# A change to a kernel

A Trainium2 kernel in raw Bass. Each change is traced through the code before it is run; then its result is given, and at the end why.

## The inputs

From the reference program:

~~~python
kernel_name = 'mk_xattn_ffn_d1_seqx_r4_75c39f'
~~~

The reference program's inputs, by name, type and shape:

~~~text
x: float32 [8, 256, 512]
ctx_2048: float32 [8, 256, 512]
L0_xattn_theta_w: float32 [128, 256]
L0_xattn_theta_b: float32 [128]
L0_xattn_phi_w: float32 [128, 256]
L0_xattn_phi_b: float32 [128]
L0_xattn_g_w: float32 [128, 256]
L0_xattn_g_b: float32 [128]
L0_xattn_ln_gamma: float32 [128, 512]
L0_xattn_ln_beta: float32 [128, 512]
L0_xattn_out_w: float32 [256, 128]
L0_xattn_out_b: float32 [256]
L0_ffn_gate_w: float32 [32, 512]
L0_ffn_w_gate: float32 [32, 512, 192]
L0_ffn_w_up: float32 [32, 512, 192]
L0_ffn_w_down: float32 [32, 192, 512]
~~~

## The kernel

This version passes the check below. Parts that the changes do not touch are left out, as marked.

~~~python
from contextlib import ExitStack
import concourse.bass as bass
from concourse import mybir
F32 = mybir.dt.float32
ALU = mybir.AluOpType
ACT = mybir.ActivationFunctionType
AX_X = mybir.AxisListType.X
P = 128
EPS = 1e-5
TOPK = 8
LOWEST = -3.0e38
F32R = mybir.dt.float32r
BF16 = mybir.dt.bfloat16
I32 = mybir.dt.int32
def build(nc, x, ctx2, proj_w, theta_b, phi_b, g_b, gamma, beta, out_w, out_b,
          gate_w, w_gate_up, w_down, out):
    NB, D, T = x.shape
    L = out_w.shape[0]
    E, HC, _, I = w_gate_up.shape
    H, I = HC * P, I // 2
    U = D // P
    NG = NB * U
    TC = T // P
    I2 = I - P
    VARH_AFTER = 2
    WARM, WARM_OUT, WARM_FIRST = 20, 10, (28, 38, 10)
    SHARED = 3
    FILL, FILL_LAST = (3, 2), (2, 4)
    LATE = 6, 6
    assert L == P and H == T
    TOK = NB * D
    REGION = P + TOK
    NT = TOK * TOPK // P + E
    RW = H + E + 1
    LEAST = TOK * TOPK // P
    SLOTS = 8
    G = 32
    LOADS, BLOCKS = HC + 1, 16
    EARLY, ROW_BITS = 2 * SLOTS + 2, 17
    assert TOPK == SLOTS and G * HC == P
    NTX = NT + SLOTS
    SPARE = E * REGION
    assert SPARE < 1 << ROW_BITS
    GU, DN, GH = HC * 2 * I, 2 * H, HC * I
# ... lines 45 to 47 left out
    with ExitStack() as es:
        def sb(name, shape, dt=F32):
            return es.enter_context(nc.sbuf_tensor(name, shape, dt))
        def sem(name):
            return es.enter_context(nc.semaphore(name))
        bank = [es.enter_context(nc.psum_tensor(f"bank{i}", [P, 512], F32)) for i in range(8)]
        THETA, PHI, GPROJ, ATT = 4, 5, 6, 7
        OUTP, OUTP_LAST = (PHI, THETA), (PHI, 1)
        x_all = sb("x_all", [P, NG, T])
        ctx_all = sb("ctx_all", [P, NG, T])
# ... lines 58 to 60 left out
        mean_mat = sb("mean_mat", [P, P])
        projT = sb("projT", [P, 3, U, L])
        outT = sb("outT", [P, D])
        gateT = sb("gateT", [P, HC, E])
        th_b = sb("th_b", [P, 1])
        ph_b = sb("ph_b", [P, 1])
        gb_row = sb("gb_row", [P, L])
        o_b = sb("o_b", [P, U])
        gam = sb("gam", [P, T])
        bet = sb("bet", [P, T])
        eps = sb("eps", [P, 1])
        act_table = sb("act_table", [P, 2])
        xn1 = sb("xn1", [P, U, T])
        bn1 = sb("bn1", [P, U, 6])
        mv1 = sb("mv1", [P, U, 2])
        thX = sb("thX", [P, T])
        phX = sb("phX", [P, T])
        gX = sb("gX", [P, TC, L])
        nmax = sb("nmax", [P, TC])
        esum = sb("esum", [P, TC])
        erec = sb("erec", [P, TC])
        prob = sb("prob", [P, TC, T])
        probT = sb("probT", [P, TC, T])
        last_rows = prob[:].rearrange("p a t -> p (a t)")[:, 0:U * RW].rearrange("p (u w) -> p u w", u=U)
        y_sb = ctx_all[:, 0:4, :]
        xg = x_all[:, 0:4, :]
        xb = x_all[:, SLOTS:SLOTS + 2, :]
        xw_rows = x_all[:, SLOTS + 2:SLOTS + 4, :].rearrange("p a f -> p (a f)")[:, 0:BLOCKS * (E + 1)]
        xw = xw_rows.rearrange("p (s w) -> p s w", s=BLOCKS)
        sil = probT[:, 0:2, 0:I]
        act = probT[:, 2:4, 0:I]
        bnO = sb("bnO", [P, 6])
        mvO = sb("mvO", [P, 2])
        mu = sb("mu", [P, 1])
        dmu = sb("dmu", [P, 1])
        vO = sb("vO", [P, 1])
        rstdh = sb("rstdh", [P, 1])
        hA = sb("hA", [P, T])
        hB = sb("hB", [P, T])
        hR = sb("hR", [P, T])
        owner, tile_in = (hA[0:1, i * NTX:(i + 1) * NTX] for i in range(2))
        row_f, gu_due = (hB[0:1, i * NTX:(i + 1) * NTX] for i in range(2))
        column_need = hB[0:1, 3 * NTX - EARLY:3 * NTX]
        raw_due, turn_cmp = xn1[0:1, 0, 0:NTX], hB[0:1, 2 * NTX:2 * NTX + NT // 4 + 1]
        is_first, in_range, down_due = (hR[0:1, i * NTX:(i + 1) * NTX] for i in range(3))
        xn2 = sb("xn2", [P, U, T])
        xn2_kept = sb("xn2_kept", [P, U, RW])
        late_rows = sb("late_rows", [P, U, RW])
        bn2 = sb("bn2", [P, U, 6])
# ... lines 110 to 182 left out
        x_sorted = nc.dram_tensor("x_sorted", [SPARE + P, RW], F32, kind="Internal").ap()
# ... lines 184 to 196 left out
        S = {n: sem(n) for n in names}
        xg_loaded = [sem(f"xg_loaded{i}") for i in range(4)]
        last_scattered = [sem(f"last_scattered{k}") for k in range(TOPK)]
        added = [sem(f"added{i}") for i in range(4)]
        block = es.enter_context(nc.Block())
        def is_last(b):
            return type(b) is int and b == NB - 1
        def sorted_rows(b):
            if type(b) is int and b >= NB - 2:
                return (late_rows, late_slots) if b == NB - 2 else (last_rows, last_slots)
            return xn2_kept, slots
        def has_own_rows(b):
            return type(b) is int and b >= NB - 2
        def wait(eng, name, value):
            if type(value) is not int or value > 0:
                eng.wait_ge(S[name], value)
        def wait_apart(eng, passed, *waits):
            for on, value in waits:
                if type(value) is not int or value > 0:
                    eng.wait_ge(on, value)
                    eng.sem_inc(S[passed], 1)
        def run_steps(eng, step):
            step(-1, False, False, False, True, True)
            step(0, False, False, True, True, True)
            step(1, False, True, True, True, True)
            with eng.Fori(2, NB - 2) as b:
                step(b, True, True, True, True, True)
            step(NB - 2, True, True, True, True, False)
            step(NB - 1, True, True, True, False, False)
            step(NB, True, True, False, False, False)
            step(NB + 1, True, False, False, False, False)
# ... lines 228 to 242 left out
        def run_quarters(eng, turns, step):
            for k in range(SLOTS):
                step(k // 4, k % 4)
            with eng.Fori(SLOTS // 4, LEAST // 4) as q:
                for k in range(4):
                    step(q, k)
            with eng.Fori(LEAST // 4, NT // 4) as q:
                with eng.If(q < turns):
                    for k in range(4):
                        step(q, k)
        def quarter(eight, k):
            return 2 * eight + k // 4
        def is_before(eight, k, first):
            return type(eight) is int and SLOTS * eight + k < first
        def tile_is_before(q, k, first):
            return type(q) is int and 4 * q + k < first
        def load_x_part(eng, rows, i, groups):
            for g in groups:
                eng.dma_start(xg[G * g:G * g + G, i, :].rearrange("t (b f) -> t b f", b=HC),
                              rows[:, g * P:(g + 1) * P].rearrange("(b t) f -> t b f", t=G)).then_inc(xg_loaded[i], 16)
        def load_xw(eng, rows, i, block):
            eng.dma_start(xw[:, bass.ds(block, 1), :].rearrange("p a w -> p (a w)"), rows[:, H:RW]).then_inc(xg_loaded[i], 16)
        def early_row(eng, k, passed, row_reg, code_reg, column_reg, need_reg):
            eng.reg_load(code_reg, early_code[0:1, k:k + 1])
            eng.reg_alu(column_reg, code_reg, ROW_BITS, ALU.logical_shift_right)
            eng.reg_alu(need_reg, column_reg, 1, ALU.max)
            eng.reg_alu(row_reg, code_reg, (1 << ROW_BITS) - 1, ALU.bitwise_and)
            wait_apart(eng, passed, (S["columns_done"], eng.snap(need_reg, min_val=1, max_val=TOPK)))
            return eng.snap(row_reg, min_val=0, max_val=SPARE)
        def load_turns(eng):
            return eng.value_load(n_turns[0:1, 0:1], min_val=LEAST // 4, max_val=NT // 4)
        def load_last_turn(eng):
            return eng.value_load(n_turns[0:1, 1:2], min_val=LEAST // 4 - 1, max_val=NT // 4 - 1)
        def column_count(k):
            return 16 * (U + sum(k < late for late in LATE))
        def wait_added(eng, passed):
            eng.wait_ge(S["tables_ready"], 1)
            turns = load_turns(eng)
            wait_apart(eng, passed, *((added[i], 16 * turns) for i in range(4)))
        def gu_half(w, h):
            return w[:].rearrange("p (s a) k -> p s (a k)", s=2)[:, bass.ds(h, 1), :]
        def read_bits(eng, to, code, shift, mask, hi):
            eng.reg_alu(to, code, shift, ALU.logical_shift_right)
            if mask:
                eng.reg_alu(to, to, mask, ALU.bitwise_and)
            return eng.snap(to, min_val=0, max_val=hi)
        def load_gu_raw(eng, e, s):
            eng.dma_start(gu_half(gu_raw, s).rearrange("p a (c i) -> p (a c) i", c=HC),
                          w_gate_up[bass.ds(e, 1), :, :, :].rearrange("a c p i -> p (a c) i")).then_inc(S["gu_raw_loaded"], 16)
        def load_down_raw(eng, e, s):
            eng.dma_start(down_raw[:, bass.ds(s, 1), :].rearrange("p a (c h) -> p (a c) h", h=H),
                          w_down[bass.ds(e, 1), :, :, :].rearrange("a c p h -> p (a c) h")).then_inc(S["down_raw_loaded"], 16)
        @block.sync
        def _(sp):
            def load_x(b):
                sp.dma_start(x_all[:, bass.ds(U * b, U), :], x_v[:, bass.ds(U * b, U), :]).then_inc(S["batch_loaded"], 16)
            def load_ctx(b):
                sp.dma_start(ctx_all[:, bass.ds(U * b, U), :], ctx_v[:, bass.ds(U * b, U), :]).then_inc(S["batch_loaded"], 16)
            def load_batch(b):
                load_x(b)
                load_ctx(b)
            def store_rows(b):
                wait_apart(sp, "sp_passed", (S["x2_done"], U * b + U))
                sp.dma_start(out_v[:, bass.ds(U * b, U), :], x_all[:, bass.ds(U * b, U), :]).then_inc(S["rows_stored"], 16)
            for u in range(U):
                sp.dma_start(x_all[:, u, :], x_v[:, u, :]).then_inc(S[f"first_x{u}"], 16)
            for u in range(U):
                sp.dma_start(ctx_all[:, u, :], ctx_v[:, u, :]).then_inc(S["first_ctx"], 16)
            load_x(1)
            sp.wait_ge(S["first_ctx"], 32)
# ... lines 313 to 341 left out
            def load_early(e):
                sp.wait_ge(S["gu_ready"], 2 * (e - 1))
                sp.wait_ge(S["gu_raw_loaded"], 16 * e)
                load_gu_raw(sp, e, e % 2)
                sp.wait_ge(S["down_ready"], e - 1)
                sp.wait_ge(S["down_raw_loaded"], 16 * e)
                load_down_raw(sp, e, e % 2)
# ... lines 349 to 358 left out
            for u in range(U):
                sp.wait_ge(S[f"scattered{u}"], 16 * (TOPK * (NB - 1) - LATE[u]))
            row_reg = sp.alloc_register("x_row")
            code_reg = sp.alloc_register("early_code")
            column_reg, need_reg = (sp.alloc_register(n) for n in ("column", "columns_needed"))
            def read_row(eight, k):
                if is_before(eight, k, 1) or not is_before(eight, k, EARLY):
                    sp.reg_load(row_reg, x_row[0:1, bass.ds(SLOTS * eight + k, 1)])
                else:
                    return early_row(sp, k, "sp_passed", row_reg, code_reg, column_reg, need_reg)
                return sp.snap(row_reg, min_val=0, max_val=SPARE)
            def load_tile(eight, k):
                i = k % 4
                row = read_row(eight, k)
                if not is_before(eight, k, 4):
                    sp.wait_ge(S["xT_ready"], SLOTS * eight + k - 3)
                rows = x_sorted[bass.ds(row, P), :]
                if is_before(eight, k, SHARED):
                    load_x_part(sp, rows, i, range(HC // 2))
                    if k:
                        load_xw(sp, rows, i, k)
                    return
                load_x_part(sp, rows, i, range(HC))
                block = k % BLOCKS if type(eight) is int else SLOTS * sp.snap((eight + k // SLOTS) & 1, min_val=0, max_val=1) + k % SLOTS
                load_xw(sp, rows, i, block)
            sp.wait_ge(last_scattered[TOPK - 1], column_count(TOPK - 1))
            load_tile(0, 0)
            sp.wait_ge(S["early_ready"], 1)
            for k in range(1, EARLY):
                load_tile(0, k)
            for k in range(TOPK):
                sp.wait_ge(last_scattered[k], column_count(k))
            sp.wait_ge(S["tables_ready"], 1)
            turns = load_turns(sp)
            with sp.Fori(EARLY // SLOTS, NT // SLOTS) as eight:
                with sp.If(2 * eight < turns):
                    for k in range(2, 6):
                        load_tile(eight, k)
                with sp.If(2 * eight + 1 < turns):
                    for k in range(6, 10):
                        load_tile(eight, k)
            wait_added(sp, "sp_passed")
        @block.gpsimd
        def _(pool):
            pool.memset(ident[:], 0.0).then_inc(S["const_zero"], 1)
            pool.memset(mean_mat[:], 1.0 / P).then_inc(S["const_ready"], 1)
            pool.memset(eps[:], EPS).then_inc(S["const_ready"], 1)
            pool.wait_ge(S["const_zero"], 1)
            pool.affine_select(out=ident[:], in_=ident[:], compare_op=ALU.not_equal, fill=1.0, base=0,
# ... lines 408 to 430 left out
            def scatter_column(rows, to, u, k, done):
                pool.indirect_dma_start(out=x_sorted, out_offset=bass.IndirectOffsetOnAxis(ap=to[:, u, k:k + 1], axis=0),
                                        in_=rows[:, u, :], in_offset=None).then_inc(done, 16)
            def scatter(b, u, lo, hi):
                if lo == 0:
                    wait_apart(pool, "pool_passed", (S[f"slots_ready{u}"], b + 1), (S[f"xn2_kept{u}"], b + 1))
                for k in range(lo, hi):
                    scatter_column(xn2_kept, slots, u, k, S[f"scattered{u}"])
            def step(b, old, prev, cur, nxt, nxt2):
                if old:
                    scatter(b - 2, 0, 0, TOPK)
                    scatter(b - 2, 1, 0, TOPK)
# ... lines 443 to 446 left out
            for u in range(U):
                wait_apart(pool, "pool_passed", (S[f"slots_ready{u}"], NB - 1), (S["xn2_ready"], U * (NB - 2) + u + 1))
                for k in reversed(range(LATE[u], TOPK)):
                    scatter_column(late_rows, late_slots, u, k, S[f"scattered{u}"])
            def scatter_last(k):
                for u in range(U):
                    if k < LATE[u]:
                        scatter_column(late_rows, late_slots, u, k, last_scattered[k])
                for u in range(U):
                    if k == TOPK - 1:
                        wait_apart(pool, "pool_passed", (S[f"slots_ready{u}"], NB), (S["xn2_ready"], U * (NB - 1) + u + 1))
                    scatter_column(last_rows, last_slots, u, k, last_scattered[k])
            def column_landed(k):
                wait_apart(pool, "columns_done", (last_scattered[k], column_count(k)))
            for k in reversed(range(1, TOPK)):
                scatter_last(k)
                if k < TOPK - 2:
                    column_landed(k + 2)
            pool.wait_ge(S["tables_ready"], 1)
            pool.wait_ge(S["rows_stored"], 16 * (NB + 1))
            first_reg = pool.alloc_register("first")
            def add_tile(sixteen, k):
                j, i, q = BLOCKS * sixteen + k, k % 4, BLOCKS // 4 * sixteen + k // 4
                pool.reg_load(first_reg, first_tile[0:1, bass.ds(j, 1)])
                with pool.If(pool.snap(first_reg, min_val=0, max_val=1) > 0):
                    wait_apart(pool, "pool_passed", *((added[n], 16 * q + 16 * (n < i)) for n in range(4)))
                wait_apart(pool, "pool_passed", (S["y_evac"], j + 1))
                pool.indirect_dma_start(out=out, out_offset=bass.IndirectOffsetOnAxis(ap=xw[:, k, E:E + 1].bitcast(I32), axis=0),
                                        in_=y_sb[:, i, :], in_offset=None, compute_op=ALU.add).then_inc(added[i], 16)
            turns = load_turns(pool)
            add_tile(0, 0)
            column_landed(2)
            add_tile(0, 1)
            scatter_last(0)
            column_landed(1)
            add_tile(0, 2)
            column_landed(0)
            for k in range(3, BLOCKS):
                add_tile(0, k)
            with pool.Fori(1, NT // BLOCKS) as sixteen:
                for n in range(BLOCKS // 4):
                    with pool.If(BLOCKS // 4 * sixteen + n < turns):
                        for k in range(4 * n, 4 * n + 4):
                            add_tile(sixteen, k)
        @block.scalar
        def _(act_e):
            act_e.dma_start(projT[:, 0, :, :].rearrange("p u l -> p (u l)"), proj_w[0]).then_inc(S["proj_loaded"], 16)
            act_e.dma_start(projT[:, 1:3, :, :].rearrange("p k u l -> p k (u l)"), proj_w[1:3].rearrange("k p w -> p k w")).then_inc(S["proj_loaded"], 16)
            act_e.dma_start(th_b[:], theta_b.rearrange("(l a) -> l a", a=1)).then_inc(S["vec_loaded"], 16)
            act_e.dma_start(ph_b[:], phi_b.rearrange("(l a) -> l a", a=1)).then_inc(S["vec_loaded"], 16)
            act_e.dma_start(gb_row[:], g_b.rearrange("(a l) -> a l", a=1).to_broadcast([P, L])).then_inc(S["vec_loaded"], 16)
            act_e.wait_ge(S["const_ready"], 7)
            act_e.preload_act_table_set("natural_log_exp_and_others")
            act_e.activation(act_table[:, 0:1], eps[:], ACT.Exp)
            def evac_theta(b):
                act_e.wait_ge(S["theta_done"], b + 1)
                act_e.activation(thX[:], bank[THETA][:], ACT.Identity, bias=th_b[:]).then_inc(S["theta_ready"], 1)
            def guess_rstd(n, lo, hi, *ready):
                for name, count in ready:
                    act_e.wait_ge(S[name], count)
                act_e.activation(ln12[:, lo:hi], var12[:, lo:hi], ACT.Ln).then_inc(S["ln_done"], 1)
                act_e.wait_ge(S["ln_done"], n)
                act_e.activation(guess12[:, lo:hi], ln12[:, lo:hi], ACT.Exp, scale=-0.5).then_inc(S["guess_ready"], 1)
            def guess_rstdh(n):
                act_e.wait_ge(S["varh_ready"], n)
                act_e.activation(lnh[:], varh[:], ACT.Ln).then_inc(S["lnh_done"], 1)
                act_e.wait_ge(S["lnh_done"], n)
                act_e.activation(guessh[:], lnh[:], ACT.Exp, scale=-0.5).then_inc(S["guessh_ready"], 1)
            def relu(n):
                act_e.wait_ge(S["hB_ready"], n)
                wait(act_e, "outp_done", U * n - U)
                act_e.activation(hR[:], hB[:], ACT.Relu).then_inc(S["h_ready"], 1)
            def keep_rows(b, u):
                wait(act_e, f"scattered{u}", 16 * TOPK * b)
                act_e.activation(xn2_kept[:, u, 0:H], xn2[:, u, :], ACT.Copy).then_inc(S[f"xn2_kept{u}"], 1)
            def split_first_hi(e):
                act_e.wait_ge(S["gu_raw_loaded"], 16 * (e + 1))
                act_e.activation(gu_half(gu_hi, e), gu_half(gu_raw, e), ACT.Copy).then_inc(S["gu_hi_ready"], 2)
                act_e.wait_ge(S["down_raw_loaded"], 16 * (e + 1))
                act_e.activation(down_hi[:, e, :], down_raw[:, e, :], ACT.Copy).then_inc(S["down_hi_ready"], 1)
            def step(b, old, prev, cur, nxt, nxt2):
                if cur:
# ... lines 529 to 561 left out
                if cur:
                    if prev:
                        act_e.wait_ge(S["pv_done"], b)
                    for s in range(TC):
                        act_e.wait_ge(S["pt_done"], TC * b + s + 1)
                        act_e.activation(probT[:, s, :], bank[s if is_last(b) else s % 2][:], ACT.Copy).then_inc(S["pt_copied"], 1)
                    if is_last(b):
                        keep_rows(b - 2, 1)
# ... lines 570 to 577 left out
                if prev:
                    for u in range(U):
                        act_e.wait_ge(S["xnT_done"], U * b - U + u + 1)
                        wait(act_e, "logits_done", U * b - U)
                        act_e.activation(xnTb[:, u, :, :], bank[2 + u][:].rearrange("p (c t) -> p c t", c=HC), ACT.Copy).then_inc(S["xnT_ready"], 1)
                    if not old:
                        split_first_hi(1)
# ... lines 585 to 597 left out
            def load_shared(k):
                if k == 0:
                    act_e.reg_load(row_reg, x_row[0:1, 0:1])
                    row = act_e.snap(row_reg, min_val=0, max_val=SPARE)
                else:
                    row = early_row(act_e, k, "act_passed", row_reg, code_reg, column_reg, need_reg)
                rows = x_sorted[bass.ds(row, P), :]
                load_x_part(act_e, rows, k, range(HC // 2, HC))
                if k == 0:
                    load_xw(act_e, rows, k, k)
# ... lines 608 to 624 left out
            def read_due(j):
                act_e.reg_load(due_reg, act_due[0:1, bass.ds(j, 1)])
            def split_gu_hi(gu_due, level=0):
                done = act_e.snap(gu_done_reg, min_val=4, max_val=2 * E)
                with act_e.If(done < gu_due):
                    wait_apart(act_e, "act_passed", (S["gu_raw_loaded"], 8 * (done & 126) + 16))
                    piece = act_e.snap(done & 3, min_val=0, max_val=3)
                    act_e.activation(gu_hi[:, bass.ds(piece, 1), :], gu_raw[:, bass.ds(piece, 1), :], ACT.Copy).then_inc(S["gu_hi_ready"], 1)
                    act_e.reg_alu(gu_done_reg, gu_done_reg, 1, ALU.add)
                    if not level:
                        split_gu_hi(gu_due, 1)
            def split_down_hi(down_due, j):
                done = act_e.snap(down_done_reg, min_val=2, max_val=E)
                with act_e.If(done < down_due):
                    wait_apart(act_e, "act_passed", (S["down_raw_loaded"], 16 * done + 16), (S["y_done"], j - 1))
                    h = act_e.snap(done & 1, min_val=0, max_val=1)
                    act_e.activation(down_hi[:, bass.ds(h, 1), :], down_raw[:, bass.ds(h, 1), :], ACT.Copy).then_inc(S["down_hi_ready"], 1)
                    act_e.reg_alu(down_done_reg, down_done_reg, 1, ALU.add)
            def load_coming_gu(is_first):
                with act_e.If(is_first > 0):
                    e = act_e.snap(gu_raw_reg, min_val=4, max_val=E - 1)
                    wait_apart(act_e, "act_passed", (S["gu_ready"], 2 * e - 2), (S["gu_raw_loaded"], 16 * e))
                    load_gu_raw(act_e, e, act_e.snap(e & 1, min_val=0, max_val=1))
                    act_e.reg_alu(gu_raw_reg, gu_raw_reg, 1, ALU.add)
            def load_coming_down(due):
                with act_e.If(act_e.snap(down_raw_reg, min_val=4, max_val=E) < due):
                    e = act_e.snap(down_raw_reg, min_val=4, max_val=E - 1)
                    wait_apart(act_e, "act_passed", (S["down_ready"], e - 1), (S["down_raw_loaded"], 16 * e))
                    load_down_raw(act_e, e, act_e.snap(e & 1, min_val=0, max_val=1))
                    act_e.reg_alu(down_raw_reg, down_raw_reg, 1, ALU.add)
            def xT_hi_part(j, s):
                act_e.wait_ge(S["xT_ready"], j + 1)
                act_e.activation(xT_hi[:, s, :], xb[:, s, :], ACT.Copy).then_inc(S["xT_hi_ready"], 1)
            def split_act_hi(j, o):
                act_e.wait_ge(S["actT_done"], j + 1)
                act_e.activation(aA_hi[:, o, :], bank[4 + o][:, 0:P], ACT.Copy)
                act_e.activation(aB[0:I2, o, :], bank[4 + o][0:I2, P:2 * P], ACT.Copy).then_inc(S["aT_hi_ready"], 1)
            def evac_y(j, i, used):
                act_e.wait_ge(S["y_done"], j + 1)
                if used is not None:
                    act_e.wait_ge(added[i], used)
                act_e.activation(y_sb[:, i, :], bank[6 + i % 2][:], ACT.Copy).then_inc(S["y_evac"], 1)
            def ffn(q, k):
                j = 4 * q + k
                s, o = k % 2, 1 - k % 2
                read_due(j)
                act_e.wait_ge(S["gu_done"], j + 1)
                act_e.activation(sil[:, s, :], bank[2 + s][:, 0:I], ACT.Silu).then_inc(S["sil_ready"], 1)
                xT_hi_part(j + 2, s)
                if not tile_is_before(q, k, 1):
                    split_act_hi(j - 1, o)
                split_gu_hi(read_bits(act_e, gu_due_reg, due_reg, 13, 0, 2 * E))
                split_down_hi(read_bits(act_e, down_due_reg, due_reg, 7, 63, E), j)
                load_coming_gu(read_bits(act_e, gu_raw_due_reg, due_reg, 0, 1, 1))
                load_coming_down(read_bits(act_e, down_raw_due_reg, due_reg, 1, 63, E))
                if not tile_is_before(q, k, 2):
                    evac_y(j - 2, (k - 2) % 4, None if tile_is_before(q, k, 6) else 16 * (q + (k - 6) // 4 + 1))
            act_e.reg_mov(gu_done_reg, 4)
            act_e.reg_mov(down_done_reg, 2)
            act_e.reg_mov(gu_raw_reg, 4)
            act_e.reg_mov(down_raw_reg, 4)
            for k in range(2):
                xT_hi_part(k, k)
            act_e.wait_ge(S["tables_ready"], 1)
            run_quarters(act_e, turns, ffn)
            split_act_hi(4 * last + 3, 1)
            evac_y(4 * last + 2, 2, 16 * last)
            evac_y(4 * last + 3, 3, 16 * last)
            act_e.wait_ge(S["gu_raw_loaded"], 16 * E)
            act_e.wait_ge(S["down_raw_loaded"], 16 * E)
        @block.vector
        def _(dve):
            def rows_of(tensor, g):
                return tensor[:, bass.ds(g, 1), :].rearrange("p a t -> p (a t)")
            def row_stats(b):
                first = type(b) is int and b == 0
                if not first:
                    wait_apart(dve, "dve_passed", (S["batch_loaded"], 32 * b + 32))
                for u in range(U):
                    if first:
                        wait_apart(dve, "dve_passed", (S[f"first_x{u}"], 16))
                    m = dve.bn_stats(bn1[:, u, :], rows_of(x_all, U * b + u))
                m.then_inc(S["bn1_done"], 1)
                wait_apart(dve, "dve_passed", (S["bn1_done"], b + 1))
                for u in range(U):
                    m = dve.bn_aggr(mv1[:, u, :], bn1[:, u, :])
                m.then_inc(S["mv1_ready"], 1)
                dve.wait_ge(S["mv1_ready"], b + 1)
                dve.tensor_scalar(var1, mv1[:, :, 1], EPS, None, ALU.add).then_inc(S["var1_ready"], 1)
            def make_slots(b, u):
                rows, to = sorted_rows(b)
                if not has_own_rows(b):
                    wait(dve, f"scattered{u}", 16 * TOPK * b)
                dve.wait_ge(S["wrec_ready"], b + 1)
                dve.tensor_scalar(rows[:, u, H:H + E], ez[:, u, :], wrec[:, u:u + 1], None, ALU.mult)
                dve.tensor_copy(rows[:, u, RW - 1:RW].bitcast(I32), token_no[:, bass.ds(U * b + u, 1)])
                dve.tensor_scalar(to[:, u, :], key8[:, u, :], -1.0, None, ALU.add).then_inc(S[f"slots_ready{u}"], 1)
            def refine_rstd(n, lo, hi):
                dve.wait_ge(S["guess_ready"], n)
                guess, term = guess12[:, lo:hi], term12[:, lo:hi]
                dve.scalar_tensor_tensor(term, guess, -0.5, guess, ALU.mult, ALU.mult).then_inc(S["half_ready"], 1)
                dve.wait_ge(S["half_ready"], n)
                dve.tensor_tensor(term, term, var12[:, lo:hi], ALU.mult).then_inc(S["term_ready"], 1)
                dve.wait_ge(S["term_ready"], n)
                dve.scalar_tensor_tensor(rstd12[:, lo:hi], term, 1.5, guess, ALU.add, ALU.mult).then_inc(S["rstd_ready"], 1)
            def refine_rstdh(n):
                dve.wait_ge(S["guessh_ready"], n)
                dve.scalar_tensor_tensor(termh[:], guessh[:], -0.5, guessh[:], ALU.mult, ALU.mult).then_inc(S["halfh_ready"], 1)
                dve.wait_ge(S["halfh_ready"], n)
                dve.tensor_tensor(termh[:], termh[:], varh[:], ALU.mult).then_inc(S["termh_ready"], 1)
                dve.wait_ge(S["termh_ready"], n)
                dve.scalar_tensor_tensor(rstdh[:], termh[:], 1.5, guessh[:], ALU.add, ALU.mult).then_inc(S["rstdh_ready"], 1)
            def normalise_input(b):
                dve.wait_ge(S["rstd_ready"], b + 1)
                wait(dve, "g_done", b)
                for u in range(U):
                    m = dve.tensor_scalar(xn1[:, u, :], rows_of(x_all, U * b + u),
                                          mv1[:, u, 0:1], rstd1[:, u:u + 1], ALU.subtract, ALU.mult)
                m.then_inc(S["xn1_ready"], 1)
            def output_variance(b):
                dve.wait_ge(S["mm2_done"], b)
                dve.tensor_scalar(varh[:], bank[GPROJ][:, 0:1], EPS, None, ALU.add).then_inc(S["varh_ready"], 1)
            def normalise_output(b):
                dve.wait_ge(S["mu_ready"], b)
                dve.scalar_tensor_tensor(hA[:], bank[ATT][:], mu[:], gam[:], ALU.subtract, ALU.mult).then_inc(S["hA_ready"], 1)
                refine_rstdh(b)
                dve.wait_ge(S["hA_ready"], b)
                wait(dve, "h_ready", b - 1)
                dve.wait_ge(S["rstdh_ready"], b)
                dve.scalar_tensor_tensor(hB[:], hA[:], rstdh[:], bet[:], ALU.mult, ALU.add).then_inc(S["hB_ready"], 1)
            def split_first_gu_lo(e):
                dve.wait_ge(S["gu_hi_ready"], 2 * e + 2)
                dve.tensor_tensor(gu_half(gu_lo, e), gu_half(gu_raw, e), gu_half(gu_hi, e).bitcast(F32), ALU.subtract).then_inc(S["gu_ready"], 2)
            def split_first_down_lo(e):
                dve.wait_ge(S["down_hi_ready"], e + 1)
                dve.tensor_tensor(down_lo[:, e, :], down_raw[:, e, :], down_hi[:, e, :].bitcast(F32), ALU.subtract).then_inc(S["down_ready"], 1)
            def count_tiles():
                dve.wait_ge(S["count_done"], 1)
                dve.tensor_copy(n_col[:], bank[1][0:E, 0:1]).then_inc(S["n_col_ready"], 1)
                dve.wait_ge(S["n_col_ready"], 1)
                dve.tensor_scalar(n_cmp[:], tile_no[:, 0:TOK // P], float(P), n_col[:], ALU.mult, ALU.is_lt).then_inc(S["n_cmp_ready"], 1)
                dve.tensor_tensor(row_after[:], rowbase_col[:], n_col[:], ALU.add).then_inc(S["n_col_ready"], 1)
                dve.wait_ge(S["n_cmp_ready"], 1)
                dve.tensor_reduce(n_tile0[:], n_cmp[:], AX_X, ALU.add).then_inc(S["n_tile0_ready"], 1)
                dve.wait_ge(S["n_tile0_ready"], 1)
                dve.tensor_scalar(n_tile_b[:], n_tile0[:], 1.0, None, ALU.max).then_inc(S["n_tile_ready"], 1)
                dve.tensor_scalar(n_tile[:], n_tile0[:], 1.0, None, ALU.max).then_inc(S["n_tile_ready"], 1)
            def step(b, old, prev, cur, nxt, nxt2):
                if nxt and not cur:
# ... lines 774 to 785 left out
                def add_context():
                    xs = x_all[:, bass.ds(U * b, U), :]
                    dve.tensor_tensor(xs, xs, ctx_all[:, bass.ds(U * b, U), :], ALU.add).then_inc(S["xc_ready"], 1)
                def find_slots():
                    dve.wait_ge(S["mask_ready"], b - 1)
# ... lines 791 to 802 left out
                def sort_slots():
                    wait_apart(dve, "dve_passed", (S["key_ready"], b - 1))
                    for u in range(U):
                        m = dve.max(key8[:, u, :], key[:, u, :])
                    m.then_inc(S["key8_ready"], 1)
                    dve.wait_ge(S["wsum_ready"], b - 1)
                    dve.reciprocal(wrec[:], wsum[:]).then_inc(S["wrec_ready"], 1)
                def invert_sums():
                    dve.wait_ge(S["exp_ready"], TC * b + TC)
                    if prev:
                        wait(dve, "pn_ready", b)
                    dve.reciprocal(erec[:], esum[:]).then_inc(S["erec_ready"], 1)
# ... lines 815 to 838 left out
                if prev:
                    dve.wait_ge(S["xc_ready"], b)
                    def add_output(u):
                        xs = rows_of(x_all, U * b - U + u)
                        dve.wait_ge(S["outp_done"], U * b - U + u + 1)
                        dve.scalar_tensor_tensor(xs, bank[(OUTP if cur else OUTP_LAST)[u]][:], o_b[:, u:u + 1], xs, ALU.add, ALU.add).then_inc(S["x2_done"], 1)
                    def output_stats(u):
                        wait_apart(dve, "dve_passed", (S["x2_done"], U * b - U + u + 1))
                        dve.bn_stats(bn2[:, u, :], rows_of(x_all, U * b - U + u)).then_inc(S["bn2_done"], 1)
# ... lines 848 to 858 left out
                    dve.wait_ge(S["mv2_ready"], b)
                    dve.tensor_scalar(var2, mv2[:, :, 1], EPS, None, ALU.add).then_inc(S["var2_ready"], 1)
                if ends:
                    find_slots()
                def attention_stats():
                    wait_apart(dve, "dve_passed", (S["pv_done"], b + 1))
                    dve.bn_stats(bnO[:], bank[ATT][:]).then_inc(S["bnO_done"], 1)
                    wait_apart(dve, "dve_passed", (S["bnO_done"], b + 1))
                    dve.bn_aggr(mvO[:], bnO[:]).then_inc(S["bnO_ready"], 1)
# ... lines 868 to 873 left out
                def mean_and_variance():
                    dve.wait_ge(S["mm1_done"], b + 1)
                    dve.wait_ge(S["bnO_ready"], b + 1)
                    dve.tensor_copy(mu[:], bank[PHI][:, 0:1]).then_inc(S["mu_ready"], 1)
                    dve.wait_ge(S["mu_ready"], b + 1)
                    dve.tensor_tensor(dmu[:], mvO[:, 0:1], mu[:], ALU.subtract).then_inc(S["dmu_ready"], 1)
                    dve.wait_ge(S["dmu_ready"], b + 1)
                    dve.scalar_tensor_tensor(vO[:], dmu[:], dmu[:], mvO[:, 1:2], ALU.mult, ALU.add).then_inc(S["v_ready"], 1)
# ... lines 882 to 937 left out
            dve.tensor_tensor(cum_before[:], cum_col[:], n_tile[:], ALU.subtract).then_inc(S["cum_ready"], 1)
            dve.tensor_scalar(past[:], tile_no[:], cum_col[:], None, ALU.is_ge).then_inc(S["past_ready"], 1)
            dve.wait_ge(S["n_col_ready"], 2)
            dve.scalar_tensor_tensor(first_row[:], cum_col[:], float(-P), row_after[:], ALU.mult, ALU.add).then_inc(S["first_row_ready"], 1)
# ... lines 942 to 950 left out
            dve.tensor_copy(n_turns[:, 0:1], n_turns_f[:]).then_inc(S["turns_ready"], 1)
            dve.tensor_scalar(n_turns[:, 1:2], n_turns_f[:], -1.0, None, ALU.add).then_inc(S["turns_ready"], 1)
            dve.wait_ge(S["row_done"], 1)
            dve.scalar_tensor_tensor(row_f, tile_no[0:1, :], float(P), bank[7][0:1, 0:NTX], ALU.mult, ALU.add).then_inc(S["row_f_ready"], 1)
            dve.wait_ge(S["row_f_ready"], 1)
            dve.tensor_scalar(x_row[:], row_f, float(SPARE), None, ALU.min).then_inc(S["rows_ready"], 1)
            dve.wait_ge(S["owner_done"], 1)
            dve.tensor_copy(owner, bank[4][0:1, 0:NTX]).then_inc(S["owner_ready"], 1)
            dve.tensor_tensor(tile_in, tile_no[0:1, :], bank[5][0:1, 0:NTX], ALU.subtract).then_inc(S["owner_ready"], 1)
            dve.wait_ge(S["owner_ready"], 2)
            dve.tensor_scalar(column_need, owner[:, 0:EARLY], float(TOPK - 1), 1.0, ALU.min, ALU.add).then_inc(S["need_ready"], 1)
            dve.tensor_scalar(expert_of[:], owner, float(E - 1), None, ALU.min).then_inc(S["owner_ready"], 1)
            dve.wait_ge(S["need_ready"], 1)
            dve.scalar_tensor_tensor(early_code[:], column_need, float(1 << ROW_BITS), row_f[:, 0:EARLY], ALU.mult, ALU.add).then_inc(S["early_ready"], 1)
            dve.wait_ge(S["owner_ready"], 3)
            dve.tensor_scalar(experts_next[:, 0:NTX - 1], owner[:, 1:NTX], float(E - 1), 1.0, ALU.min, ALU.add).then_inc(S["rows_ready"], 1)
            dve.tensor_scalar(is_first, tile_in, 0.0, None, ALU.is_equal).then_inc(S["due_found"], 1)
            dve.tensor_scalar(in_range, owner, 2.0, None, ALU.is_ge).then_inc(S["due_found"], 1)
            dve.tensor_scalar(gu_due, tile_in, 3.0, 1.0, ALU.min, ALU.max).then_inc(S["due_found"], 1)
            dve.tensor_scalar(down_due, tile_in, 4.0, None, ALU.is_ge).then_inc(S["due_found"], 1)
            dve.scalar_tensor_tensor(raw_due, tile_in, 2.0, owner, ALU.is_ge, ALU.add).then_inc(S["due_found"], 1)
            dve.wait_ge(S["due_found"], 5)
# ... lines 973 to 981 left out
            dve.wait_ge(S["due_found"], 12)
            dve.tensor_scalar(down_due, down_due, float(E), None, ALU.min).then_inc(S["due_found"], 1)
            dve.scalar_tensor_tensor(raw_due, raw_due, 2.0, is_first, ALU.mult, ALU.add).then_inc(S["due_found"], 1)
            dve.wait_ge(S["due_found"], 14)
# ... lines 986 to 989 left out
            def block_of(q, i):
                return 4 * (q % 4) + i if type(q) is int else 4 * dve.snap(q & 3, min_val=0, max_val=3) + i
            def transpose_x(q, k):
                n, i = divmod(k, 4)
                if not tile_is_before(q, k, 2):
                    dve.wait_ge(S["xT_lo_ready"], 4 * q + k - 1)
                dve.wait_ge(xg_loaded[i], 16 * LOADS * (q + n + 1))
                dve.transpose(xb[:, i % 2, :].rearrange("p (c b t) -> p b c t", c=HC, b=HC),
                              xg[:, i, :]).then_inc(S["xT_ready"], 1)
            def xT_lo_part(j, s):
                dve.wait_ge(S["xT_hi_ready"], j + 1)
                dve.tensor_tensor(xT_lo[:, s, :], xb[:, s, :], xT_hi[:, s, :].bitcast(F32), ALU.subtract).then_inc(S["xT_lo_ready"], 1)
            due_reg, expert_reg, gu_due_reg, down_due_reg, gu_done_reg, down_done_reg = (
                dve.alloc_register(n) for n in ("due", "expert", "gu_due", "down_due", "gu_split", "down_split"))
            def split_gu_lo(gu_due, level=0):
                done = dve.snap(gu_done_reg, min_val=4, max_val=2 * E)
                with dve.If(done < gu_due):
                    wait_apart(dve, "dve_passed", (S["gu_hi_ready"], done + 1))
                    piece = dve.snap(done & 3, min_val=0, max_val=3)
                    dve.tensor_tensor(gu_lo[:, bass.ds(piece, 1), :], gu_raw[:, bass.ds(piece, 1), :],
                                      gu_hi[:, bass.ds(piece, 1), :].bitcast(F32), ALU.subtract).then_inc(S["gu_ready"], 1)
                    dve.reg_alu(gu_done_reg, gu_done_reg, 1, ALU.add)
                    if not level:
                        split_gu_lo(gu_due, 1)
            def split_down_lo(down_due):
                done = dve.snap(down_done_reg, min_val=2, max_val=E)
                with dve.If(done < down_due):
                    wait_apart(dve, "dve_passed", (S["down_hi_ready"], done + 1))
                    h = dve.snap(done & 1, min_val=0, max_val=1)
                    dve.tensor_tensor(down_lo[:, bass.ds(h, 1), :], down_raw[:, bass.ds(h, 1), :],
                                      down_hi[:, bass.ds(h, 1), :].bitcast(F32), ALU.subtract).then_inc(S["down_ready"], 1)
                    dve.reg_alu(down_done_reg, down_done_reg, 1, ALU.add)
            def split_act_lo(j, o):
                dve.wait_ge(S["aT_hi_ready"], j + 1)
                dve.tensor_tensor(aA_lo[:, o, :], bank[4 + o][:, 0:P], aA_hi[:, o, :].bitcast(F32), ALU.subtract)
                dve.tensor_tensor(aB[I2:2 * I2, o, :], bank[4 + o][0:I2, P:2 * P], aB[0:I2, o, :].bitcast(F32), ALU.subtract).then_inc(S["aT_lo_ready"], 1)
            def ffn(q, k):
                j = 4 * q + k
                s, o = k % 2, 1 - k % 2
                transpose_x(q, k + 2)
                dve.reg_load(due_reg, dve_due[0:1, bass.ds(j, 1)])
                e = read_bits(dve, expert_reg, due_reg, 0, E - 1, E - 1)
                split_gu_lo(read_bits(dve, gu_due_reg, due_reg, 11, 0, 2 * E))
                split_down_lo(read_bits(dve, down_due_reg, due_reg, 5, 63, E))
                dve.wait_ge(S["sil_ready"], j + 1)
                dve.scalar_tensor_tensor(act[:, s, :], sil[:, s, :], xw_rows[:, bass.ds((E + 1) * block_of(q, k) + e, 1)], bank[2 + s][:, I:2 * I],
                                         ALU.mult, ALU.mult).then_inc(S["act_ready"], 1)
                xT_lo_part(j + 2, s)
                if not tile_is_before(q, k, 1):
                    split_act_lo(j - 1, o)
# ... lines 1040 to 1052 left out
        def _(pe):
# ... lines 1054 to 1056 left out
            def keep_clock(n):
                for _ in range(n):
                    pe.matmul(bank[GPROJ][:, T // 2:T], gu_hi[:, 0, 0:P], gu_hi[:, 0, 0:T // 2], start=True, stop=True)
            def fill(n):
                for _ in range(n):
                    pe.matmul(bank[0][:], zero_b[:, 0:P], zero_b[:], start=True, stop=True)
            def theta(b):
                pe.wait_ge(S["batch_loaded"], 32 * b + 32)
                for u in range(U):
                    m = pe.matmul(bank[THETA][:], projT[:, 0, u, :], ctx_all[:, bass.ds(U * b + u, 1), :].rearrange("p a t -> p (a t)"),
                                  start=(u == 0), stop=(u == U - 1))
                m.then_inc(S["theta_done"], 1)
            def step(b, old, prev, cur, nxt, nxt2):
# ... lines 1070 to 1078 left out
                def mean_variance(n):
                    pe.wait_ge(S["v_ready"], n)
                    pe.matmul(bank[GPROJ][:, 0:1], mean_mat[:], vO[:], start=True, stop=True).then_inc(S["mm2_done"], 1)
# ... lines 1082 to 1084 left out
                def count_masks():
                    pe.wait_ge(S["mask_ready"], b - 1)
                    wait(pe, "mask_sum_ready", b - 2)
                    for u in range(U):
                        pos = bank[THETA][:, (2 * U + u) * E:(2 * U + u + 1) * E]
                        pe.matmul(pos, ones_b[:], mask_sum[:], start=True, stop=False)
                        if u:
                            pe.matmul(pos, ones_b[:], mask[:, 0, :], start=False, stop=False)
                        m = pe.matmul(pos, tri[:], mask[:, u, :], start=False, stop=True)
                    m.then_inc(S["pos_done"], 1)
# ... lines 1095 to 1122 left out
                def outp():
                    pe.wait_ge(S["h_ready"], b)
                    if nxt:
                        pe.wait_ge(S["phi_ready"], b + 2)
                    for u in range(U):
                        if u and nxt:
                            pe.wait_ge(S["theta_ready"], b + 2)
                        elif u and old and cur:
                            pe.wait_ge(S["key0_ready"], b - 1)
                        pe.matmul(bank[(OUTP if cur else OUTP_LAST)[u]][:], outT[:, u * P:(u + 1) * P], hR[:], start=True, stop=True).then_inc(S["outp_done"], 1)
                if ends:
                    fill(FILL_LAST[0])
# ... lines 1135 to 1146 left out
                    def pv(s):
                        pe.wait_ge(S["pt_copied"], TC * b + s + 1)
                        return pe.matmul(bank[ATT][:], gX[:, s, :], probT[:, s, :], start=(s == 0), stop=(s == TC - 1))
# ... lines 1150 to 1171 left out
                def mean_of_means():
                    pe.wait_ge(S["bnO_ready"], b + 1)
                    pe.matmul(bank[PHI][:, 0:1], mean_mat[:], mvO[:, 0:1], start=True, stop=True).then_inc(S["mm1_done"], 1)
# ... lines 1175 to 1222 left out
            def transpose_act(j, o):
                pe.wait_ge(S["act_ready"], j + 1)
                pe.transpose(bank[4 + o][:, 0:P], act[:, o, 0:P], ident[:])
                pe.transpose(bank[4 + o][0:I2, P:2 * P], act[:, o, P:I], ident[:]).then_inc(S["actT_done"], 1)
            def down(j, i, first):
# ... lines 1228 to 1232 left out
                if not first:
                    pe.wait_ge(S["y_evac"], j - 1)
                def part(w, lo, hi):
                    return w[:, bass.ds(h, 1), lo:hi].rearrange("p a i -> p (a i)")
# ... lines 1237 to 1242 left out
            def read_next_expert(j, i):
                pe.reg_load(found_reg, experts_next[0:1, bass.ds(j, 1)])
                pe.reg_alu(experts_reg[i], found_reg, 1, ALU.max)
                pe.reg_alu(half_reg[i], experts_reg[i], 1, ALU.add)
                pe.reg_alu(half_reg[i], half_reg[i], 1, ALU.bitwise_and)
            def ffn(eight, k):
                j = SLOTS * eight + k
                s, o, i = k % 2, 1 - k % 2, k % 4
                pe.reg_alu(gu_need_reg, experts_reg[i], 2, ALU.mult)
                h = pe.snap(half_reg[i], min_val=0, max_val=1)
                begun = j + 1 if type(j) is int else pe.snap(j + 1)
                pe.wait_ge(S["gu_ready"], pe.snap(gu_need_reg, min_val=2, max_val=2 * E))
                pe.wait_ge(S["xT_hi_ready"], begun)
                out_gu = bank[2 + s][:, 0:2 * I]
                def gate_up(w, c):
                    return gu_half(w, h)[:, :, c * 2 * I:(c + 1) * 2 * I].rearrange("p a i -> p (a i)")
                for c in range(HC):
                    pe.matmul(out_gu, xT_hi[:, s, c * P:(c + 1) * P], gate_up(gu_hi, c), start=(c == 0), stop=False)
                    pe.matmul(out_gu, xT_hi[:, s, c * P:(c + 1) * P], gate_up(gu_lo, c), start=False, stop=False)
                read_next_expert(j, (k + 1) % 4)
                if not is_before(eight, k, 1):
                    transpose_act(j - 1, o)
                pe.wait_ge(S["xT_lo_ready"], begun)
                for c in range(HC):
                    m = pe.matmul(out_gu, xT_lo[:, s, c * P:(c + 1) * P], gate_up(gu_hi, c), start=False, stop=(c == HC - 1))
                m.then_inc(S["gu_done"], 1)
                if not is_before(eight, k, 2):
                    down(j - 2, (k - 2) % 4, is_before(eight, k, 4))
# ... lines 1271 to 1278 left out
_INS = ['x', 'ctx_2048', 'proj_w', 'L0_xattn_theta_b', 'L0_xattn_phi_b', 'L0_xattn_g_b',
        'L0_xattn_ln_gamma', 'L0_xattn_ln_beta', 'out_w', 'L0_xattn_out_b', 'gate_w', 'w_gate_up', 'w_down']
_TOKENS, _H = 8 * 256, 512
_OUTS = [((_TOKENS + P, _H), 'float32')]
def kernel(**inputs):
# ... lines 1284 to 1287 left out
    def by_chunk(w):
        e, h, i = w.shape
        return w.reshape(e, 4, h // P, P // 4, i).transpose(0, 2, 1, 3, 4).reshape(e, h // P, P, i)
    def by_row(w):
        n, m = w.shape
        return w.T.reshape(m // P, P, n).transpose(1, 0, 2).reshape(P, m // P * n)
    down = inputs['L0_ffn_w_down']
    last = down[:, P:, :]
# ... lines 1296 to 1303 left out
    for name in _INS:
        a = _np.ascontiguousarray(inputs[name])
        arrays[f"in_{name}_dram"] = a
        args.append(nc.dram_tensor(f"in_{name}_dram", a.shape, _mybir.dt.from_np(a.dtype), kind="ExternalInput").ap())
    for i, (shape, dtype) in enumerate(_OUTS):
        dt = _mybir.dt.from_np(_np.dtype(dtype))
        args.append(nc.dram_tensor(f"out_{i}_dram", shape, dt, kind="ExternalOutput").ap())
# ... lines 1311 to 1315 left out
~~~

## The check

Each version is built for the chip and then run in the instruction-level simulator with its race detector on. The run must end, and the outputs must be finite and agree with the reference within bounds. A version can fail by a data race, a semaphore race, a deadlock, NaN or inf, wrong values, a read of memory that it has not written, or a refusal by the build. The simulator fills memory that was never written with NaN and refuses most reads of bytes that still belong to an earlier tile.

## Change 1, to the kernel above

~~~diff
--- before.py
+++ after.py
@@ -82,7 +82,7 @@
         prob = sb("prob", [P, TC, T])
         probT = sb("probT", [P, TC, T])
         last_rows = prob[:].rearrange("p a t -> p (a t)")[:, 0:U * RW].rearrange("p (u w) -> p u w", u=U)
-        y_sb = ctx_all[:, 0:4, :]
+        y_sb = ctx_all[:, 0:8, :]
         xg = x_all[:, 0:4, :]
         xb = x_all[:, SLOTS:SLOTS + 2, :]
         xw_rows = x_all[:, SLOTS + 2:SLOTS + 4, :].rearrange("p a f -> p (a f)")[:, 0:BLOCKS * (E + 1)]
@@ -380,6 +380,8 @@
                     return
                 load_x_part(sp, rows, i, range(HC))
                 block = k % BLOCKS if type(eight) is int else SLOTS * sp.snap((eight + k // SLOTS) & 1, min_val=0, max_val=1) + k % SLOTS
+                if not is_before(eight, k, BLOCKS):
+                    wait_apart(sp, "sp_passed", (added[i], 16 * (SLOTS // 4 * eight + k // 4 - BLOCKS // 4 + 1)))
                 load_xw(sp, rows, i, block)
             sp.wait_ge(last_scattered[TOPK - 1], column_count(TOPK - 1))
             load_tile(0, 0)
@@ -470,9 +472,9 @@
                 pool.reg_load(first_reg, first_tile[0:1, bass.ds(j, 1)])
                 with pool.If(pool.snap(first_reg, min_val=0, max_val=1) > 0):
                     wait_apart(pool, "pool_passed", *((added[n], 16 * q + 16 * (n < i)) for n in range(4)))
-                wait_apart(pool, "pool_passed", (S["y_evac"], j + 1))
+                wait_apart(pool, "pool_passed", (added[i], 16 * q), (S["y_evac"], j + 1))
                 pool.indirect_dma_start(out=out, out_offset=bass.IndirectOffsetOnAxis(ap=xw[:, k, E:E + 1].bitcast(I32), axis=0),
-                                        in_=y_sb[:, i, :], in_offset=None, compute_op=ALU.add).then_inc(added[i], 16)
+                                        in_=y_sb[:, k % 8, :], in_offset=None, compute_op=ALU.add).then_inc(added[i], 16)
             turns = load_turns(pool)
             add_tile(0, 0)
             column_landed(2)
@@ -659,11 +661,18 @@
                 act_e.wait_ge(S["actT_done"], j + 1)
                 act_e.activation(aA_hi[:, o, :], bank[4 + o][:, 0:P], ACT.Copy)
                 act_e.activation(aB[0:I2, o, :], bank[4 + o][0:I2, P:2 * P], ACT.Copy).then_inc(S["aT_hi_ready"], 1)
-            def evac_y(j, i, used):
+            def evac_y(j, turn, i, used):
+                if type(turn) is int:
+                    slot = 4 * (turn % 2) + i
+                else:
+                    if i == 0:
+                        act_e.reg_alu(y_turn_reg, turn, 1, ALU.bitwise_and)
+                        act_e.reg_alu(y_turn_reg, y_turn_reg, 2, ALU.logical_shift_left)
+                    slot = act_e.snap(y_turn_reg, min_val=0, max_val=4) + i
                 act_e.wait_ge(S["y_done"], j + 1)
                 if used is not None:
                     act_e.wait_ge(added[i], used)
-                act_e.activation(y_sb[:, i, :], bank[6 + i % 2][:], ACT.Copy).then_inc(S["y_evac"], 1)
+                act_e.activation(y_sb[:, bass.ds(slot, 1), :].rearrange("p a h -> p (a h)"), bank[6 + i % 2][:], ACT.Copy).then_inc(S["y_evac"], 1)
             def ffn(q, k):
                 j = 4 * q + k
                 s, o = k % 2, 1 - k % 2
@@ -678,7 +687,9 @@
                 load_coming_gu(read_bits(act_e, gu_raw_due_reg, due_reg, 0, 1, 1))
                 load_coming_down(read_bits(act_e, down_raw_due_reg, due_reg, 1, 63, E))
                 if not tile_is_before(q, k, 2):
-                    evac_y(j - 2, (k - 2) % 4, None if tile_is_before(q, k, 6) else 16 * (q + (k - 6) // 4 + 1))
+                    evac_y(j - 2, q + (k - 2) // 4, (k - 2) % 4, None if tile_is_before(q, k, 10) else 16 * (q + (k - 6) // 4))
+            y_turn_reg = act_e.alloc_register("y_turn")
+            act_e.reg_mov(y_turn_reg, 4)
             act_e.reg_mov(gu_done_reg, 4)
             act_e.reg_mov(down_done_reg, 2)
             act_e.reg_mov(gu_raw_reg, 4)
@@ -688,8 +699,8 @@
             act_e.wait_ge(S["tables_ready"], 1)
             run_quarters(act_e, turns, ffn)
             split_act_hi(4 * last + 3, 1)
-            evac_y(4 * last + 2, 2, 16 * last)
-            evac_y(4 * last + 3, 3, 16 * last)
+            evac_y(4 * last + 2, last, 2, 16 * last)
+            evac_y(4 * last + 3, last, 3, 16 * last)
             act_e.wait_ge(S["gu_raw_loaded"], 16 * E)
             act_e.wait_ge(S["down_raw_loaded"], 16 * E)
         @block.vector
~~~

### Trace

1. Hunks in order.
 - `y_sb` widens from 4 to 8 groups of `ctx_all`.
 - SP's `load_tile` waits on `added[i]` before `load_xw` from tile 16 on.
 - Pool's `add_tile` gains a wait `(added[i], 16 * q)` and reads `y_sb[:, k % 8, :]`.
 - ACT's `evac_y` takes a `turn`, picks one of 8 slots (through `y_turn_reg` when the turn is dynamic) and writes `y_sb[:, bass.ds(slot, 1), :]`.
 - `ffn` on ACT passes a turn and a smaller `used`. A register is allocated and set to 4.
 - The two tail calls pass `last` as the turn.

2. Space and shape. `_TOKENS, _H = 8 * 256, 512` fits NB=8, D=256, T=H=512, so U=2 and NG=16. `ctx_all` has 16 groups, so 0:8 is in range and nothing new is allocated in SBUF. Groups 4 to 7 hold the context of batches 2 and 3.

3. Are groups 4 to 7 still wanted when ACT first writes them? The printed readers are PE's `theta` and DVE's `add_context`, which precede the ffn on their own engines. The write for tile 4 follows `act_e.wait_ge(S["y_done"], j + 1)`, which PE raises after ffn work that itself waited for DVE's `xT_lo_ready`. Both engines' earlier reads are therefore behind that wait. The loads of `ctx_all` were consumed through `batch_loaded` before that. Whether a name in lines 110 to 182 also lies on `ctx_all` is not visible; no printed line shows one.

4. Do the slots agree between ACT and Pool? Pool uses j = 16·sixteen + k, so `k % 8` equals j % 8. ACT uses 4·(turn % 2) + i with tile = 4·turn + i, which is also tile mod 8. Static trips: q=0, k=2 gives turn 0, i=0, slot 0; q=1, k=0 gives turn 0, i=2, slot 2; q=1, k=2 gives turn 1, slot 4, tile 4; q=1, k=3 gives slot 5.

5. The register carries the slot base into the dynamic part. Is it stale on the first dynamic trip? At q=2, k=0 the tile is 6, with i=2, so the register is not updated. `act_e.reg_mov(y_turn_reg, 4)` ran beforehand, giving 4+2=6, which is right. k=1 gives 7. At k=2, i=0 and the turn is q+0=2: 2&1=0, shifted to 0, so tile 8 goes to slot 0; tile 9 goes to slot 1. At q=3, k=0, tile 10 has i=2 with the register still 0, so slot 2. At q=3, k=2 the register becomes 4 and tile 12 goes to slot 4. Each use calls `act_e.snap` afresh, so a cached value is not reused across the rewrite.

6. The tail. `evac_y(4 * last + 2, last, 2, 16 * last)` has i=2 and does not update the register. The last taken quarter is q = last, assuming that `last` is the value of `load_last_turn` (its reading is left out). Its k=2 call set the register from turn `last`. Slots 2 and 3 of that half follow. Quarters skipped by `eng.If(q < turns)` leave the register alone.

7. Is a slot overwritten while an add still reads it? Tile 4·turn+i reuses the slot of turn-2, the (turn-1)-th add on `added[i]`, so the count needed is 16·(turn-1). For k=2,3, (k-6)//4 = -1, giving 16·(q-1) with turn q. For k=0,1, it is -2, giving 16·(q-2) with turn q-1. Both match. `tile_is_before(q, k, 10)` gives None exactly for tiles 0 to 7. Tile 8 (q=2, k=2) waits for 16, the add of tile 0. The tail's 16·last is stronger than needed and reachable, since it asks only for adds of turn last-1 and before.

8. Could `added[i]` reach such a count through increments of two DMAs at once? The Trainium skill's DMA page warns that two DMAs in flight on one semaphore can meet a count before the first has landed. The old ACT wait kept one add per semaphore in flight; the relaxed one no longer does. The new Pool wait `(added[i], 16 * q)` precedes the issue of add 4q+i and requires all q earlier adds on that semaphore. One DMA per semaphore remains, so the counts in ACT, SP and Pool are unambiguous.

9. Adds to one `out` row. An expert's first tile still waits for every earlier add through `first_reg`. Otherwise add j still waits for add j-4, as before through the evacuation, so the overlap among adds has not grown.

10. `xw` blocks. The add of tile j-16 reads its row numbers from `xw[:, k, E:E + 1]`, and SP overwrites that block for tile j. With evacuation no longer held back, the implied order is looser, so the new SP wait matters. Its count is 16·(2·eight + k//4 - 4 + 1). For eight=0, k=16, i=0 it is 16: the add of tile 0. For k=17 it is `added[1]` at 16. For eight=2, k=2 (tile 18) it is 16·1 on `added[2]`; for k=9 (tile 25) it is 16·(4+2-3)=48 on `added[1]`, whose third add is tile 9 = 25-16. All agree. DVE's read of the weight for tile j-16 precedes the transpose that raised `xT_ready` to j-3 on the in-order DVE queue.

11. Can SP's new wait deadlock? At tile 16 SP already needs `xT_ready` at 13. The add of tile 0 needs `y_evac` 1, `tables_ready` and `rows_stored`. Tile 0's down part runs at PE's ffn 2, which needs x tiles far below 16. The tables do not need a tile beyond these, and the printed `rows_stored` increments are issued by SP's store helper, whose calls are left out but belong to the batches. For tile 17, add 1 comes before `scatter_last(0)`, with no need of later loads. In the loop, tile j waits for add j-16, which needs loads only a few tiles past j-16. The Pool wait for add j-4 points backward too.

12. PE's `down` waits for `S["y_evac"], j - 1` on banks 6 and 7; the evacuation count still rises once per tile in order, and `bank[6 + i % 2]` is unchanged. No PSUM conflict arises.

13. Operand legality. The ACT output is [P, 512] after the rearrange, with a dynamic start of 0 to 7 within 8 groups. `reg_alu(y_turn_reg, turn, ...)` takes a loop expression as source where printed calls use registers; nothing printed refuses it, but this is the one builder question left. `y_turn_reg` is allocated before `run_quarters` runs, so the closure finds it.

14. Weighing. Slots, counts and the single in-flight add all check out. The riskiest access is SP's overwrite of an `xw` block whose row numbers a slow add may still read; the line `wait_apart(sp, "sp_passed", (added[i], ...))` closes it. Remaining doubt lies in an unseen alias on `ctx_all` and the expression given to `reg_alu`. The version is expected to pass.

Verdict before the run: it passes the check (chance of passing: 77 in 100).

### Result

The version passed the check.

## Why change 1 passed

A near version failed with a data race:

~~~text
RaceCondition: Single-core race (core 0)
WRITE(x_all) without proper synchronization with prior op READ(x_all) that updates added0 to 16, but this WRITE only waited on added0 >= 0. The current op is SDMA packets on HWDGE queue of SP (qSPDynamicHW) engines 0,1,2,3,4,5,6,7,8,9,10,11,12,13,14,15 (#119 on engine 0).
Prior Instruction I-1580 :  PL DMACopy out=[dt.float32@out_0_dram_set:[[512, 2176], [1, 512]]] in=[dt.float32@ctx_all_set:[[8192, 128], [1, 512]], dt.int32@x_all_set+5152:[[8192, 128], [1, 1]], R[Pool_last_index_1578]] queue=qPoolDynamic mode=Copy oob_is_err=True cce_op=AluOpType.add single_packet=False ant_dge_precooked=False  update:S[added0]+=16
[cut]
~~~

From that version to this one:

~~~diff
--- before.py
+++ after.py
@@ -381,4 +381,6 @@
                 load_x_part(sp, rows, i, range(HC))
                 block = k % BLOCKS if type(eight) is int else SLOTS * sp.snap((eight + k // SLOTS) & 1, min_val=0, max_val=1) + k % SLOTS
+                if not is_before(eight, k, BLOCKS):
+                    wait_apart(sp, "sp_passed", (added[i], 16 * (SLOTS // 4 * eight + k // 4 - BLOCKS // 4 + 1)))
                 load_xw(sp, rows, i, block)
             sp.wait_ge(last_scattered[TOPK - 1], column_count(TOPK - 1))
@@ -661,5 +663,11 @@
                 act_e.activation(aB[0:I2, o, :], bank[4 + o][0:I2, P:2 * P], ACT.Copy).then_inc(S["aT_hi_ready"], 1)
             def evac_y(j, turn, i, used):
-                slot = 4 * (turn % 2) + i if type(turn) is int else 4 * act_e.snap(turn & 1, min_val=0, max_val=1) + i
+                if type(turn) is int:
+                    slot = 4 * (turn % 2) + i
+                else:
+                    if i == 0:
+                        act_e.reg_alu(y_turn_reg, turn, 1, ALU.bitwise_and)
+                        act_e.reg_alu(y_turn_reg, y_turn_reg, 2, ALU.logical_shift_left)
+                    slot = act_e.snap(y_turn_reg, min_val=0, max_val=4) + i
                 act_e.wait_ge(S["y_done"], j + 1)
                 if used is not None:
@@ -681,4 +689,6 @@
                 if not tile_is_before(q, k, 2):
                     evac_y(j - 2, q + (k - 2) // 4, (k - 2) % 4, None if tile_is_before(q, k, 10) else 16 * (q + (k - 6) // 4))
+            y_turn_reg = act_e.alloc_register("y_turn")
+            act_e.reg_mov(y_turn_reg, 4)
             act_e.reg_mov(gu_done_reg, 4)
             act_e.reg_mov(down_done_reg, 2)
~~~

The easiest break is the reuse of an `xw` block. `load_xw` for tile 16 writes block 0, and the accumulating DMA of tile 0 takes its row numbers from `xw[:, k, E:E + 1]`.

In the kernel before the change, ACT closed this. `evac_y` for tile 4 waited for `added[0]` at 16, and it stood on the ACT queue before the Silu that DVE needed before transposing tile 12. SP waits for that transpose as `xT_ready` 13. With eight `y_sb` slots the first wait for add 0 moves to tile 8. That evacuation follows Silu 10 on ACT, and tile 12's transpose needs `sil_ready` only up to 10, so nothing on that chain waits for add 0.

The message shows this: SP's write to `x_all` had waited only for `added0 >= 0`. The prior read starts at `x_all_set+5152`, which is 10·512 + 32: block 0, column E with E = 32. The writer is likely tile 16's `load_xw`.

The added `wait_apart(sp, "sp_passed", (added[i], 16 * ...))` gives 16 for tile 16, so add 0 has finished. The rule, from the message and the DMA skill page, is that a wait for the full completion count orders a later write after that DMA, and a partial count does not. The `y_turn_reg` hunks do not touch this pair.

On a chip. No chip run of this version is shown, and a pass in the simulator leaves that open.

The trace in hindsight. The forecast was right. Step 10 decided it: it found the block reuse and recounted SP's waits, 16 for tiles 16 to 18 and 48 for tile 25, which hold.

Step 7 is false in one place: "None exactly for tiles 0 to 7". Quarter 2 is a `Fori` value, so `tile_is_before` returns False there; tiles 6 and 7 get a wait of 16·(2-2) = 0. None covers tiles 0 to 5. The wait of 0 is harmless.

Step 3 rested on unseen lines for an alias of `ctx_all`, step 6 on the left-out reading of `last`, and step 11 on left-out `rows_stored` calls. The pass settles these for the simulator, along with step 13's doubt whether the build takes `turn` in `reg_alu`.

To carry over. When extra buffers let an evacuation wait for an older DMA, check every other buffer that DMA reads, here its index column, for a refill that was ordered only through the old, tighter wait.
